# A change to a kernel

A Trainium2 kernel in raw Bass. Each change is traced through the code before it is run; then its result is given, and at the end why.

## The inputs

From the reference program:

~~~python
kernel_name = 'mk_flamingo_gated_d2_seqx_r8_d053f9'
~~~

The reference program's inputs, by name, type and shape:

~~~text
x: float32 [2, 512, 128]
ctx_1024: float32 [2, 77, 128]
g_xattn: float32 [2]
g_ffn: float32 [2]
L0_xattn_Wq: float32 [128, 512]
L0_xattn_Wkv: float32 [128, 1024]
L0_xattn_Wout: float32 [512, 128]
L0_xattn_gm: float32 [128]
L0_xattn_bm: float32 [128]
L0_xattn_gl: float32 [128]
L0_xattn_bl: float32 [128]
L0_ffn_w1: float32 [512, 128]
L0_ffn_conv_w: float32 [512, 1, 3]
L0_ffn_conv_b: float32 [512]
L0_ffn_w2: float32 [128, 512]
L1_xattn_Wq: float32 [128, 128]
L1_xattn_bq: float32 [128]
L1_xattn_Wk: float32 [128, 128]
L1_xattn_bk: float32 [128]
L1_xattn_Wv: float32 [128, 128]
L1_xattn_bv: float32 [128]
L1_xattn_Wo: float32 [128, 128]
L1_xattn_bo: float32 [128]
L1_ffn_gate_w: float32 [8, 128]
L1_ffn_wg: float32 [8, 64, 128]
L1_ffn_wu: float32 [8, 64, 128]
L1_ffn_wd: float32 [8, 128, 64]
L1_ffn_sg: float32 [64, 128]
L1_ffn_su: float32 [64, 128]
L1_ffn_sd: float32 [128, 64]
~~~

## The kernel

This version passes the check below. Parts that the changes do not touch are left out, as marked.

~~~python
from contextlib import ExitStack
import numpy as np
import concourse.bass as bass
from concourse import mybir
F32 = mybir.dt.float32
F32R = mybir.dt.float32r
BF16 = mybir.dt.bfloat16
U32 = mybir.dt.uint32
ALU = mybir.AluOpType
ACT = mybir.ActivationFunctionType
AX = mybir.AxisListType
P = 128
D = 128
B = 2
S = 512
C = 77
QT = S // P
NT = B * QT
H0, DH0 = 8, 64
IN0 = H0 * DH0
KEYS0 = S + C
KP = 5 * P
KEVEN = KEYS0 + 1
KA = 296
K0 = 512 - KA
HID = 512
HC = HID // P
H1, DH1 = 16, 8
HH = H1 // 2
E1, F1 = 8, 64
MH = E1 * F1
MT = MH + F1
EPS = 1e-5
MAGIC = float(1.5 * 2 ** 23)
SLOTS = 3
COLS = ["gl", "bl", "gm", "bm", "bq", "bqs", "bk", "bks", "bv", "gx0", "gx1", "gf0", "gf1"]
CONV_W = len(COLS)
CONV_B = CONV_W + 3 * HC
NCOL = CONV_B + HC + 1
K_ID, K_ONE, K_IOTA, K_MASK = 0, P, 2 * P, 2 * P + E1
K_CQ = K_MASK + H1
K_SQ = K_CQ + S
K_CK = K_SQ + S
K_SK = K_CK + C
NCONST = K_SK + C
def steps():
    def attention(b):
        out = []
        for h in range(H0):
            units = [("u", b, h, qt) for qt in range(QT)]
            out += units[:2]
            if h + 1 < H0:
                out += [("q", b, (h + 1) // 2)] * (h % 2) + [("k", b, h + 1)]
            if (b, h) == (0, 2):
                out += [("s", b)]
            out += units[2:3] + ([("o", b, h - 1)] if h else []) + units[3:]
        return out
    def begin(b):
        return [("x0", b), ("q", b, 0), ("k", b, 0)]
    def values(b):
        return [("v", b, j) for j in range(3)]
    def rest(b):
        out = [("o", b, H0 - 1), ("-",), ("f1", b)] + [("f2", b, c) for c in range(HC)]
        out += [("f3", b, t) for t in range(QT)] + [("f4", b, t) for t in range(QT)]
        out += [("a3", b), ("a1", b), ("a2", b)]
        out += [("a4", b, t, h) for t in range(QT) for h in range(2)] + [("-",), ("-",)]
        out += [("a6", b), ("-",), ("m1", b), ("m3", b)]
        out += [("m2", b, t) for t in range(QT)] + [("m4", b, t) for t in range(QT)]
        return out
    def spread(few, many):
        out, done = [], 0
        for n, item in enumerate(many):
            out.append(item)
            until = (n + 1) * len(few) // len(many)
            out += few[done:until]
            done = until
        return out
    few = [item for item in rest(0) if item != ("-",)]
    one, two = attention(0), attention(1)
    return (begin(0) + values(0) + one[:-3] + begin(1) + one[-3:] + two[:2] + values(1)
            + spread(few, two[2:]) + [("-",)] * 4 + rest(1))
STEPS = steps()
AT = {item: n for n, item in enumerate(STEPS) if item != ("-",)}
REAL = [item for item in STEPS if item != ("-",)]
NTH = {item: n for n, item in enumerate(REAL)}
EAGER = ("q", "k", "v", "u", "o", "a4")
def upto(item):
    return sum(x[0] == item[0] for x in REAL[:NTH[item] + 1])
def mega_kernel(nc, x, ctx, ctxT, cols, wq, wk, wv, wout, w1T, w2T, l1w, bo, wgu, wdT, const, out):
    stack = ExitStack()
    with stack:
        def sb(name, shape, dt=F32):
            return stack.enter_context(nc.sbuf_tensor(name, shape, dt))
        def sem(name):
            return stack.enter_context(nc.semaphore(name))
        slots = [stack.enter_context(nc.psum_tensor(f"slot{i}", [P, 2 * 512], F32)) for i in range(SLOTS)]
        accs = [stack.enter_context(nc.psum_tensor(f"acc{i}", [P, 512], F32)) for i in range(2)]
        X = sb("X", [P, NT, D])
        CT = sb("CT", [C, B, D])
        CTT = sb("CTT", [P, B, C])
        COL = sb("COL", [P, NCOL])
        WQ = sb("WQ", [P, IN0])
        WK = sb("WK", [P, H0, P])
        WV = sb("WV", [P, IN0])
        WOUT = sb("WOUT", [P, H0, D])
        W1 = sb("W1", [P, HID])
        W2 = sb("W2", [P, HC, D])
        L1W = sb("L1W", [P, 6, D])
        BO = sb("BO", [1, D])
        WGU = sb("WGU", [P, 2 * MT + E1])
        WD = sb("WD", [P, 5, D])
        K = sb("K", [P, NCONST])
        ident, ones = K[:, K_ID:K_ID + P], K[:, K_ONE:K_ONE + P]
        identb = sb("identb", [P, P], BF16)
        bnx = sb("bnx", [P, 4, NT, 6])
        mvx = sb("mvx", [P, 4, NT, 2])
        vex = sb("vex", [P, 4, NT])
        bnc = sb("bnc", [C, B, 6])
        mvc = sb("mvc", [C, B, 2])
        vec = sb("vec", [C, B])
        mhalf = sb("mhalf", [P, NT])
        tg = sb("tg", [P, 4])
        ws = sb("ws", [P, 2, 4])
        cw = sb("cw", [P, 3 * HC])
        g2 = sb("g2", [P, 1])
        aq = sb("aq", [P, NT, 4])
        aq2 = sb("aq2", [P, NT, 4])
        nm0 = sb("nm0", [P, SLOTS])
        sum0 = sb("sum0", [P, B, H0, QT])
        rec0 = sb("rec0", [P, B, H0, QT])
        mx1 = sb("mx1", [P, 4, HH])
        rec1 = sb("rec1", [P, NT, H1])
# ... lines 133 to 139 left out
        XN = sb("XN", [P, NT, D])
        CN = sb("CN", [C, B, D])
        LT = sb("LT", [P, B, KEVEN])
        XQT = X2T = X3T = LT[:, :, 0:S]
        Q = sb("Q", [P, 2, 2, S], F32R)
        KH = sb("KH", [P, 2, KEVEN], F32R)
        KL = sb("KL", [P, 2, KEVEN], F32R)
        V = sb("V", [P, 5, H0, 2, DH0], F32R)
        PR = sb("PR", [P, SLOTS, KP])
        PH = sb("PH", [P, 2, 5, 2 * P], F32R)
        PL = sb("PL", [P, 2, 5, 2 * P], F32R)
        OT = sb("OT", [P, 2, S])
        X1 = sb("X1", [P, NT, D])
        X2 = X
        W1Q = sb("W1Q", [P, HID])
        W2Q = sb("W2Q", [P, HC * D], BF16)
        YC = sb("YC", [P, HC, S])
        TH = sb("TH", [P, 2, S])
        QM = sb("QM", [P, 2, HID])
        QB = sb("QB", [P, 4, HID], BF16)
        QBT = sb("QBT", [P, 2, HID], BF16)
        RC = sb("RC", [P, 2, S])
        Q1 = sb("Q1", [P, S])
        K1 = sb("K1", [P, B, C])
        KBD = sb("KBD", [P, H1, C])
# ... lines 165 to 170 left out
        HB = TH
        SHT = sb("SHT", [P, QT, F1])
        HM = sb("HM", [P, QT, MT])
        HT = sb("HT", [P, 2, KP])
        Y = X
# ... lines 176 to 218 left out
        rounded = sem("rounded")
        qb_ready = sem("qb_ready")
        qbt_ready = sem("qbt_ready")
        f_done = sem("f_done")
        x2_ready = sem("x2_ready")
        x2t_ready = sem("x2t_ready")
        q1_ready = sem("q1_ready")
        kv1_ready = sem("kv1_ready")
        shifted = sem("shifted")
        exp1_ready = sem("exp1_ready")
        p1_turned = sem("p1_turned")
        pt1_ready = sem("pt1_ready")
        pv1_done = sem("pv1_done")
        a1_ready = sem("a1_ready")
        a1t_ready = sem("a1t_ready")
        ya_done = sem("ya_done")
        x3_ready = sem("x3_ready")
        x3t_ready = sem("x3t_ready")
        logits_copied = sem("logits_copied")
        logits_ready = sem("logits_ready")
        exps_ready = sem("exps_ready")
        shared_tanh = sem("shared_tanh")
        shared_ready = sem("shared_ready")
        weights_ready = sem("weights_ready")
        gate_tanh = sem("gate_tanh")
        hid_ready = sem("hid_ready")
        hidw_ready = sem("hidw_ready")
        ht_ready = sem("ht_ready")
        ym_done = sem("ym_done")
        y_ready = sem("y_ready")
        block = stack.enter_context(nc.Block())
        heads_out = [item for item in REAL if item[0] == "o"]
        def value_chunks(j):
            return [(0, 2 * j, P), (1, 2 * j + 1, P)] if j < 2 else [(0, 4, C)]
        def last_read(item):
            n = upto(item)
            return {"u": (pt_ready, n), "x0": (lt_ready, 2 * n), "v": (v_ready, 2 * n - n // 3), "q": (q_ready, 2 * n), "k": (k_ready, n),
                    "s": (wmean_ready, n), "o": (o_added, QT * n), "f1": (xqt_ready, n), "f2": (conv_done, n),
                    "f3": (rounded, n), "f4": (x2_ready, n), "a3": (kv1_ready, n), "a1": (x2t_ready, n),
                    "a2": (q1_ready, n), "a4": (a1_ready, n), "a6": (x3_ready, n), "m1": (x3t_ready, n),
                    "m3": (shared_ready, n), "m2": (hid_ready, n), "m4": (y_ready, n)}[item[0]]
        def slot(item):
            return slots[NTH[item] % SLOTS]
        def col(name):
            return COL[:, COLS.index(name):COLS.index(name) + 1]
        def walk(stages, late, ahead=None):
            for i in range(len(STEPS) + 4):
                due = [(n, f, STEPS[i - k]) for n, f in enumerate(stages) for k in range(min(i + 1, 5))
                       if i - k < len(STEPS) and STEPS[i - k] != ("-",)
                       and k == (late[n] if STEPS[i - k][0] == "u" else n)]
                if i < len(STEPS) and STEPS[i][0] not in EAGER:
                    due.sort(key=lambda d: (0, d[0]) if d[2][0] == "u" else (1, -d[0]))
                due.sort(key=lambda d: d[2][0] != "u" or d[0] != ahead)
                for n, f, item in due:
                    f(item)
        @block.sync
        def _(sp):
            xv = x.rearrange("(t p) d -> p t d", p=P)
            for b in range(B):
                sp.dma_start(X[:, b * QT:(b + 1) * QT, :], xv[:, b * QT:(b + 1) * QT, :]).then_inc(ld[f"x{b}"], 16)
            sp.dma_start(WV[:], wv).then_inc(ld["wv"], 16)
            sp.dma_start(WK[:], wk.rearrange("p (h c) -> p h c", h=H0)).then_inc(ld["wk"], 16)
            sp.dma_start(W2[:], w2T.rearrange("(c p) d -> p c d", p=P)).then_inc(ld["ffn"], 16)
            sp.dma_start(W1[:], w1T).then_inc(ld["ffn"], 16)
            sp.dma_start(WOUT[:], wout.rearrange("(h p) d -> p h d", p=P)).then_inc(ld["wout"], 16)
            sp.dma_start(L1W[:], l1w.rearrange("p (k d) -> p k d", d=D)).then_inc(ld["l1"], 16)
            sp.dma_start(BO[:], bo).then_inc(ld["l1"], 16)
            sp.dma_start(CTT[:], ctxT.rearrange("p (b c) -> p b c", b=B)).then_inc(ld["l1"], 16)
            sp.dma_start(WGU[:], wgu).then_inc(ld["moe"], 16)
            sp.dma_start(WD[:], wdT.rearrange("(c p) d -> p c d", p=P)).then_inc(ld["moe"], 16)
            ov = out.rearrange("(t p) d -> t p d", p=P)
            for t in range(NT):
                sp.wait_ge(y_ready, t + 1)
                sp.dma_start(ov[t], Y[:, t, :]).then_inc(stored, 16)
            sp.wait_ge(stored, 16 * NT)
        @block.gpsimd
        def _(pool):
            pool.memset(mhalf[:], -0.5).then_inc(pool_const, 1)
            pool.memset(LT[:, :, KEYS0:KEVEN], 0.0).then_inc(lt_pad, 1)
            pool.memset(PR[:], 0.0).then_inc(pad_ready, 1)
            pool.wait_ge(pool_const, 1)
            def rstd(n, b):
                r = slice(b * QT, (b + 1) * QT)
                pool.wait_ge(var_ready[n], b + 1)
                pool.tensor_tensor(vex[:, n, r], vex[:, n, r], mhalf[:, r], ALU.pow).then_inc(rstd_ready[n], 1)
            rstd(0, 0)
            pool.wait_ge(varc_ready, 1)
            pool.tensor_tensor(vec[:], vec[:], mhalf[0:C, 0:B], ALU.pow).then_inc(rstdc_ready, 1)
            rstd(0, 1)
            for item in REAL:
                if item[0] == "o" and item[2] == H0 - 1:
                    rstd(1, item[1])
                if item[0] == "f4" and item[2] == QT - 1:
                    rstd(2, item[1])
                if item[0] == "a6":
                    rstd(3, item[1])
                if item[0] == "m2":
                    _, b, t = item
                    m = b * QT + t
                    pool.wait_ge(weights_ready, b + 1)
                    pool.wait_ge(hid_ready, m + 1)
                    hm = HM[:, m % QT, 0:MH].rearrange("p (e f) -> p e f", e=E1)
                    pool.tensor_tensor(hm, hm, cwt[:, m, :].unsqueeze(2).broadcast_to([P, E1, F1]),
                                       ALU.mult).then_inc(hidw_ready, 1)
        @block.tensor
        def _(pe):
            def turn(dst, src, p=P):
                return pe.transpose(dst, src, ident[0:p, 0:p])
            def turn_tiles(W, b, n):
                for t in range(QT):
                    pe.wait_ge(xn_ready[n], b * QT + t + 1)
                    mm = turn(W[:, t * P:(t + 1) * P], XN[:, b * QT + t, :])
                return mm
            def front(item):
                kind, b = item[0], item[1]
                W = slot(item)
# ... lines 335 to 361 left out
                elif kind == "u":
                    _, b, h, qt = item
                    g = b * H0 + h
                    pe.wait_ge(q_ready, 2 * (g // 2 + 1))
                    pe.wait_ge(k_ready, g + 1)
# ... lines 367 to 377 left out
                elif kind == "s":
                    pe.wait_ge(wsum_ready, 2)
                    mm = pe.matmul(W[:, 0:2], ones, ws[:, 0, 0:2], start=True, stop=True)
                elif kind == "f1":
                    mm = turn_tiles(W, b, 1)
                elif kind == "f2":
                    c = item[2]
                    pe.wait_ge(xqt_ready, b + 1)
                    pe.wait_ge(w1q_ready, 1)
                    mm = pe.matmul(W[:, 0:S], W1Q[:, c * P:(c + 1) * P], XQT[:, b, :], start=True, stop=True)
                elif kind == "f3":
                    t = item[2]
                    for c in range(HC):
                        pe.wait_ge(silu_ready, upto(("f2", b, c)))
                        mm = turn(W[:, c * P:(c + 1) * P], YC[:, c, t * P:(t + 1) * P])
                elif kind == "f4":
# ... lines 394 to 396 left out
                    Wb = W[:, 0:256].bitcast(BF16)
                    for c in range(HC):
                        mm = pe.transpose(Wb[:, c * P:(c + 1) * P], QB[:, (n - 1) % 4, c * P:(c + 1) * P], identb[:])
                elif kind == "a3":
# ... lines 401 to 435 left out
                elif kind == "m4":
                    m = b * QT + item[2]
                    pe.wait_ge(hidw_ready, m + 1)
                    pe.wait_ge(shared_ready, b + 1)
                    for c in range(HC):
                        turn(W[:, c * P:(c + 1) * P], HM[:, m % QT, c * P:(c + 1) * P])
                    mm = turn(W[0:F1, 512:512 + P], HM[:, m % QT, MH:MT])
                mm.then_inc(front_done, 1)
            def back(item):
                kind, b = item[0], item[1]
                W = slot(item)
# ... lines 447 to 453 left out
                elif kind == "f4":
                    n = upto(item)
                    pe.wait_ge(qbt_ready, n)
                    pe.wait_ge(w2q_ready, 1)
                    for c in range(HC):
                        mm = pe.matmul(W[:, 512:512 + D], QBT[:, (n - 1) % 2, c * P:(c + 1) * P],
                                       W2Q[:, c * D:(c + 1) * D], start=(c == 0), stop=(c == HC - 1))
                    mm.then_inc(f_done, 1)
                elif kind == "a4":
                    n = upto(item)
                    pe.wait_ge(exp1_ready, n)
                    for h in range(HH):
                        mm = turn(W[0:C, h * P:(h + 1) * P], S1[:, (n - 1) % 3, h * C:(h + 1) * C])
                    mm.then_inc(p1_turned, 1)
                elif kind == "a6":
                    pe.wait_ge(a1t_ready, b + 1)
                    for t in range(QT):
                        o = W[:, 512 + t * D:512 + (t + 1) * D]
                        pe.matmul(o, A1T[:, t * P:(t + 1) * P], L1W[:, 5, :], start=True, stop=False)
                        mm = pe.matmul(o, ones[0:1, :], BO[:], start=False, stop=True)
                    mm.then_inc(ya_done, 1)
                elif kind == "m4":
                    n = upto(item)
                    pe.wait_ge(ht_ready, 2 * n)
                    o = W[:, 640:640 + D]
                    for c in range(HC):
                        pe.matmul(o, HT[:, (n - 1) % 2, c * P:(c + 1) * P], WD[:, c, :], start=(c == 0), stop=False)
                    pe.matmul(o, HT[0:F1, (n - 1) % 2, MH:MH + P], WD[0:F1, 4, :],
                              start=False, stop=True).then_inc(ym_done, 1)
            def tail(item):
                kind, b = item[0], item[1]
                if kind == "u" and item[3] % 2:
                    _, b, h, qt = item
                    n, g = upto(item), b * H0 + h
                    pe.wait_ge(v_ready, 5 * (b + 1))
                    pe.wait_ge(pt_ready, n)
                    if qt == 1 and g >= 2:
                        pe.wait_ge(ot_ready, g - 1)
                    o = accs[g % 2][:, (qt - 1) * P:(qt + 1) * P]
                    s = (n // 2 - 1) % 2
                    for c in range(5):
                        r = P if c < 4 else C
                        v = V[0:r, c, h, :, :].rearrange("p k d -> p (k d)")
                        pe.matmul(o, v, PH[0:r, s, c, :], start=(c == 0), stop=False)
                        mm = pe.matmul(o, v, PL[0:r, s, c, :], start=False, stop=(c == 4))
                    mm.then_inc(pv_done, 1)
                elif kind == "a4":
                    _, b, t, h = item
                    n = upto(item)
                    pe.wait_ge(pt1_ready, n)
                    for e in range(HH):
                        he = h * HH + e
                        mm = pe.matmul(slot(item)[:, e * (DH1 + 1):(e + 1) * (DH1 + 1)],
                                       PT1[:, (n - 1) % 2, e * P:(e + 1) * P], V1[:, b, he, :], start=True, stop=True)
                    mm.then_inc(pv1_done, 1)
            walk((front, back, tail), (0, 2, 3), ahead=1)
        @block.scalar
        def _(act):
            act.dma_start(K[:], const).then_inc(ld["const"], 16)
            act.dma_start(COL[:], cols).then_inc(ld["cols"], 16)
            act.dma_start(CT[:], ctx.rearrange("(b c) d -> c b d", b=B)).then_inc(ld["ctx"], 16)
            act.dma_start(WQ[:], wq).then_inc(ld["wq"], 16)
            act.wait_ge(ld["cols"], 16)
            act.activation(tg[:], COL[:, COLS.index("gx0"):COLS.index("gx0") + 4], ACT.Tanh).then_inc(gates_ready, 1)
            def first(item):
                kind, b = item[0], item[1]
                W, n = slot(item), upto(item)
                if kind == "u":
                    act.wait_ge(max_ready, n)
                    if n == 1:
                        act.wait_ge(pad_ready, 1)
                    if n > SLOTS:
                        act.wait_ge(prob_turned, n - SLOTS)
                    s, qt = (n - 1) % SLOTS, item[3]
                    act.activation(PR[:, s, 0:KEYS0], W[:, K0:K0 + KEYS0], ACT.Exp, bias=nm0[:, s:s + 1],
                                   accum_out=sum0[:, b, item[2], qt:qt + 1]).then_inc(prob_ready, 1)
                    return
                if kind in ("o", "s", "a2", "a3"):
                    return
                act.wait_ge(front_done, NTH[item] + 1)
                if kind == "x0":
                    act.activation(LT[:, b, 0:S], W[:, 0:S], ACT.Identity, bias=col("bl"),
                                   scale=col("gl")).then_inc(lt_ready, 1)
                    act.activation(LT[:, b, S:KEYS0], W[:, S:KEYS0], ACT.Identity, bias=col("bm"),
                                   scale=col("gm")).then_inc(lt_ready, 1)
                elif kind == "v":
                    if b == 1:
                        act.wait_ge(pv_done, 2 * H0)
                    for n2, c, r in value_chunks(item[2]):
                        act.activation(V[0:r, c, :, 0, :], W[0:r, n2 * 512:n2 * 512 + 512], ACT.Copy).then_inc(v_upper, 1)
                elif kind == "q":
                    if n > 2:
                        act.wait_ge(prob_turned, 8 * (n - 2))
                    for e in range(2):
                        r = slice(e * DH0, (e + 1) * DH0)
                        act.activation(Q[r, (n - 1) % 2, e, :], W[r, 0:S], ACT.Copy,
                                       scale=float(DH0) ** 0.5).then_inc(q_upper, 1)
                elif kind == "k":
                    if n > 2:
                        act.wait_ge(prob_turned, QT * (n - 2))
                    act.activation(KH[:, (n - 1) % 2, :], W[:, K0:K0 + KEVEN], ACT.Copy).then_inc(k_upper, 1)
                elif kind == "f1":
                    act.activation(XQT[:, b, :], W[:, 0:S], ACT.Copy).then_inc(xqt_ready, 1)
                elif kind == "f2":
                    c = item[2]
                    act.wait_ge(conv_scaled, 1)
# ... lines 560 to 583 left out
                elif kind == "m3":
                    act.wait_ge(logits_copied, n)
                    act.activation(SHT[:], W[:, :].rearrange("p (t c) -> p t c", t=QT)[:, :, 0:F1], ACT.Tanh,
                                   scale=0.5).then_inc(shared_tanh, 1)
                    act.wait_ge(logits_ready, n)
                    r = slice(b * QT, (b + 1) * QT)
                    act.activation(lg[:, r, :], lg[:, r, :], ACT.Exp).then_inc(exps_ready, 1)
                elif kind == "m2":
                    if n > 2:
                        act.wait_ge(hid_ready, n - 2)
                    act.activation(HB[:, (n - 1) % 2, :], W[:, 0:MH], ACT.Tanh, scale=0.5).then_inc(gate_tanh, 1)
                elif kind == "m4":
                    if n > 2:
                        act.wait_ge(ym_done, n - 2)
                    act.activation(HT[:, (n - 1) % 2, 0:MH], W[:, 0:MH], ACT.Copy).then_inc(ht_ready, 1)
                    act.activation(HT[0:F1, (n - 1) % 2, MH:MH + P], W[0:F1, MH:MH + P],
                                   ACT.Copy).then_inc(ht_ready, 1)
            def second(item):
                kind, b = item[0], item[1]
                W, n = slot(item), upto(item)
                if kind == "u":
                    act.wait_ge(prob_turned, n)
                    if n > 4:
                        act.wait_ge(pv_done, (n - 1) // 2 - 1)
                    qt = item[3]
                    act.activation(PH[:, (n - 1) // 2 % 2, :, qt % 2 * P:(qt % 2 + 1) * P], W[:, 0:KP],
                                   ACT.Copy).then_inc(pt_upper, 1)
                elif kind == "f2":
                    c = item[2]
                    act.wait_ge(conv_done, n)
                    if n > 2:
                        act.wait_ge(silu_ready, n - 2)
                    act.activation(TH[:, (n - 1) % 2, :], YC[:, c, :], ACT.Tanh, scale=0.5).then_inc(tanh_done, 1)
                elif kind == "a4":
                    act.wait_ge(p1_turned, n)
                    if n > 2:
                        act.wait_ge(pv1_done, n - 2)
                    act.activation(PT1[:, (n - 1) % 2, :], W[0:C, :], ACT.Copy).then_inc(pt1_ready, 1)
            def third(item):
                if item[0] == "u" and item[3] == QT - 1:
                    n = upto(item) // QT
                    act.wait_ge(pv_done, 2 * n)
                    if n > 2:
                        act.wait_ge(front_done, NTH[heads_out[n - 3]] + 1)
                    act.activation(OT[:, (n - 1) % 2, :], accs[(n - 1) % 2][:, :], ACT.Copy).then_inc(ot_ready, 1)
            walk((first, second, third), (1, 2, 4))
        @block.vector
        def _(dve):
            steps_done = [0]
            def link(ins):
                steps_done[0] += 1
                ins.then_inc(dve_step, 1)
                dve.wait_ge(dve_step, steps_done[0])
            def link_all(instructions):
                for ins in instructions:
                    steps_done[0] += 1
                    ins.then_inc(dve_step, 1)
                dve.wait_ge(dve_step, steps_done[0])
            def stats(n, src, m):
                link(dve.bn_stats(bnx[:, n, m, :], src[:, m, :]))
                return dve.bn_aggr(mvx[:, n, m, :], bnx[:, n, m, :])
            def all_stats(n, src, b):
                tiles = range(b * QT, (b + 1) * QT)
                link_all([dve.bn_stats(bnx[:, n, m, :], src[:, m, :]) for m in tiles])
                link_all([dve.bn_aggr(mvx[:, n, m, :], bnx[:, n, m, :]) for m in tiles])
            def variance(n, b, twice=False):
                r = slice(b * QT, (b + 1) * QT)
                s1, s2 = (1.0 + EPS, EPS * EPS) if twice else (1.0, EPS)
                dve.tensor_scalar(vex[:, n, r], mvx[:, n, r, 1], s1, s2, ALU.mult, ALU.add).then_inc(var_ready[n], 1)
            def normalise(n, src, m, out, signal):
                return dve.tensor_scalar(out, src[:, m, :], mvx[:, n, m, 0:1], vex[:, n, m:m + 1],
                                         ALU.subtract, ALU.mult).then_inc(signal, 1)
            dve.wait_ge(ld["x0"], 16)
            link_all([dve.bn_stats(bnx[:, 0, m, :], X[:, m, :]) for m in range(QT)])
            link_all([dve.bn_aggr(mvx[:, 0, m, :], bnx[:, 0, m, :]) for m in range(QT)])
            variance(0, 0, twice=True)
            dve.wait_ge(ld["ctx"], 16)
            link_all([dve.bn_stats(bnc[:, b, :], CT[:, b, :]) for b in range(B)])
            link_all([dve.bn_aggr(mvc[:, b, :], bnc[:, b, :]) for b in range(B)])
            dve.tensor_scalar(vec[:], mvc[:, :, 1], EPS, None, ALU.add).then_inc(varc_ready, 1)
            dve.wait_ge(rstd_ready[0], 1)
            for m in range(QT):
                normalise(0, X, m, XN[:, m, :], xn_ready[0])
            dve.wait_ge(rstdc_ready, 1)
            for b in range(B):
                dve.tensor_scalar(CN[:, b, :], CT[:, b, :], mvc[:, b, 0:1], vec[:, b:b + 1],
                                  ALU.subtract, ALU.mult).then_inc(cn_ready, 1)
            dve.wait_ge(ld["x1"], 16)
            link_all([dve.bn_stats(bnx[:, 0, m, :], X[:, m, :]) for m in range(QT, NT)])
            link_all([dve.bn_aggr(mvx[:, 0, m, :], bnx[:, 0, m, :]) for m in range(QT, NT)])
            variance(0, 1, twice=True)
            def first(item):
                kind, b = item[0], item[1]
                W, n = slot(item), upto(item)
                r = slice(b * QT, (b + 1) * QT)
                if kind in ("x0", "f1", "f4", "a1", "a6", "m1", "m4"):
                    return
                dve.wait_ge(front_done, NTH[item] + 1)
                if kind == "v":
                    for n2, c, rows in value_chunks(item[2]):
                        dve.wait_ge(v_upper, 5 * b + c + 1)
                        hi = V[0:rows, c, :, 0, :].bitcast(F32)
                        w = W[0:rows, n2 * 512:n2 * 512 + 512].rearrange("p (h d) -> p h d", h=H0)
                        dve.tensor_tensor(V[0:rows, c, :, 1, :], w, hi, ALU.subtract).then_inc(v_ready, 1)
                elif kind == "q":
# ... lines 689 to 704 left out
                elif kind == "o":
# ... lines 706 to 709 left out
                    dve.wait_ge(gates_ready, 1)
                    link(dve.tensor_scalar(rec, rec, tg[:, 0:1], None, ALU.mult))
                    if n > 1:
                        dve.wait_ge(o_added, QT * (n - 1))
                    for t in range(QT):
                        m = b * QT + t
                        dve.scalar_tensor_tensor(out=X1[:, m, :], in0=W[:, t * D:(t + 1) * D], scalar=rec[:, t:t + 1],
                                                 in1=(X1 if h else X)[:, m, :], op0=ALU.mult,
                                                 op1=ALU.add).then_inc(o_added, 1)
                    if h == H0 - 1:
                        dve.wait_ge(o_added, QT * n)
                        all_stats(1, X1, b)
                        variance(1, b)
                elif kind == "s":
# ... lines 724 to 728 left out
                    link_all([dve.tensor_scalar(w, w, ws[:, 1, 2 + k:3 + k], MAGIC, ALU.mult, ALU.add)
                              for k, w in enumerate((W1[:], w2f))])
                    link_all([dve.tensor_scalar(w, w, MAGIC, 1.0, ALU.subtract, ALU.min) for w in (W1[:], w2f)])
                    dve.tensor_scalar(W1Q[:], W1[:], -1.0, None, ALU.max).then_inc(w1q_ready, 1)
                    dve.tensor_scalar(W2Q[:], w2f, -1.0, None, ALU.max).then_inc(w2q_ready, 1)
                    dve.tensor_scalar(cw[:], COL[:, CONV_W:CONV_W + 3 * HC], ws[:, 1, 0:1], None,
                                      ALU.mult).then_inc(conv_scaled, 1)
                    dve.wait_ge(gates_ready, 1)
                    link(dve.tensor_tensor(g2[:], tg[:, 2:3], ws[:, 1, 1:2], ALU.mult))
                elif kind == "f2":
                    c = item[2]
                    y = YC[:, c, :]
# ... lines 741 to 745 left out
                elif kind == "f3":
# ... lines 747 to 750 left out
                    link(dve.reciprocal(a[:, 1:2], a[:, 0:1]))
                    dve.tensor_scalar(a[:, 2:3], a[:, 1:2], 127.0 / 2, None, ALU.mult).then_inc(scale_ready, 1)
                    link(dve.tensor_scalar(a[:, 3:4], a[:, 0:1], 1.0 / 127, g2[:, 0:1], ALU.mult, ALU.mult))
                elif kind == "a3":
# ... lines 755 to 757 left out
                    link_all([dve.scalar_tensor_tensor(out=RC[:, k, 0:C], in0=W[:, k * P:k * P + C],
                                                       scalar=col(("bk", "bks")[k]), in1=K[:, o:o + C],
                                                       op0=ALU.add, op1=ALU.mult) for k, o in enumerate((K_CK, K_SK))])
                    link(dve.tensor_tensor(K1[:, b, :], RC[:, 0, 0:C], RC[:, 1, 0:C], ALU.add))
                    dve.tensor_tensor(KBD[:], K1[:, b, :].unsqueeze(1).broadcast_to([P, H1, C]),
                                      K[:, K_MASK:K_MASK + H1].unsqueeze(2).broadcast_to([P, H1, C]),
                                      ALU.mult).then_inc(kv1_ready, 1)
                elif kind == "a2":
                    link_all([dve.scalar_tensor_tensor(out=RC[:, k, :], in0=W[:, k * S:(k + 1) * S],
                                                       scalar=col(("bq", "bqs")[k]), in1=K[:, o:o + S],
                                                       op0=ALU.add, op1=ALU.mult) for k, o in enumerate((K_CQ, K_SQ))])
                    dve.tensor_tensor(Q1[:, :], RC[:, 0, :], RC[:, 1, :], ALU.add).then_inc(q1_ready, 1)
                elif kind == "a4":
# ... lines 771 to 807 left out
                elif kind == "m2":
# ... lines 809 to 812 left out
                    dve.tensor_tensor(HM[:, m % QT, 0:MH], HM[:, m % QT, 0:MH], W[:, MH:2 * MH], ALU.mult).then_inc(hid_ready, 1)
            def second(item):
                kind, b = item[0], item[1]
                W, n = slot(item), upto(item)
                if kind == "x0" and b == 0:
                    dve.wait_ge(rstd_ready[0], 2)
                    for m in range(QT, NT):
                        normalise(0, X, m, XN[:, m, :], xn_ready[0])
                    dve.wait_ge(ld["const"], 16)
                    dve.tensor_copy(identb[:], ident).then_inc(identb_ready, 1)
                elif kind == "k" and n == 3:
                    dve.wait_ge(ld["ffn"], 32)
                    dve.tensor_reduce(ws[:, 0, 0:1], W1[:], AX.X, ALU.add,
# ... lines 826 to 828 left out
                elif kind == "u":
# ... lines 830 to 832 left out
                    dve.tensor_tensor(PL[:, s, :, cols2], W[:, 0:KP].rearrange("p (c q) -> p c q", c=5),
                                      PH[:, s, :, cols2].bitcast(F32), ALU.subtract).then_inc(pt_ready, 1)
                elif kind == "f2":
                    c = item[2]
                    dve.wait_ge(tanh_done, n)
                    dve.scalar_tensor_tensor(out=YC[:, c, :], in0=TH[:, (n - 1) % 2, :], scalar=1.0,
                                             in1=YC[:, c, :], op0=ALU.add, op1=ALU.mult).then_inc(silu_ready, 1)
                elif kind == "f3":
                    dve.wait_ge(rounded, n)
                    if n > 4:
                        dve.wait_ge(qbt_ready, n - 4)
                    dve.tensor_scalar(QB[:, (n - 1) % 4, :], QM[:, (n - 1) % 2, :], MAGIC, None,
                                      ALU.subtract).then_inc(qb_ready, 1)
                elif kind == "f4":
# ... lines 847 to 860 left out
                    dve.wait_ge(x3_ready, n)
                    all_stats(3, X3, b)
                    variance(3, b)
                elif kind == "m4":
                    m = b * QT + item[2]
                    dve.wait_ge(ym_done, n)
                    dve.scalar_tensor_tensor(out=Y[:, m, :], in0=W[:, 640:640 + D], scalar=tg[:, 3:4],
                                             in1=X3[:, m, :], op0=ALU.mult, op1=ALU.add).then_inc(y_ready, 1)
            def third(item):
                kind, b = item[0], item[1]
                n = upto(item)
                tiles = range(b * QT, (b + 1) * QT)
                r = slice(b * QT, (b + 1) * QT)
                if kind == "o" and item[2] == H0 - 1:
                    dve.wait_ge(rstd_ready[1], b + 1)
                    link_all([dve.tensor_scalar(XN[:, m, :], X1[:, m, :], mvx[:, 1, m, 0:1], vex[:, 1, m:m + 1],
                                                ALU.subtract, ALU.mult) for m in tiles])
                    xn = XN[:, r, :]
                    link(dve.tensor_reduce(aq[:, r, 0], xn, AX.X, ALU.max, apply_absolute_value=True))
                    link(dve.tensor_scalar(aq[:, r, 0], aq[:, r, 0], 1e-5, None, ALU.max))
                    link(dve.reciprocal(aq[:, r, 1], aq[:, r, 0]))
                    link_all([dve.tensor_scalar(aq[:, r, 2], aq[:, r, 1], 127.0, None, ALU.mult),
                              dve.tensor_scalar(aq[:, r, 3], aq[:, r, 0], 1.0 / 127, None, ALU.mult)])
                    link_all([dve.tensor_scalar(XN[:, m, :], XN[:, m, :], aq[:, m, 2:3], MAGIC,
                                                ALU.mult, ALU.add) for m in tiles])
                    for m in tiles:
                        dve.tensor_scalar(XN[:, m, :], XN[:, m, :], MAGIC, aq[:, m, 3:4],
                                          ALU.subtract, ALU.mult).then_inc(xn_ready[1], 1)
                elif kind == "f4" and item[2] == QT - 1:
                    dve.wait_ge(rstd_ready[2], b + 1)
                    for m in tiles:
                        normalise(2, X2, m, XN[:, m, :], xn_ready[2])
                elif kind == "a4":
                    m, h = b * QT + item[2], item[3]
                    dve.wait_ge(pv1_done, n)
                    o = slot(item)[:, 0:HH * (DH1 + 1)].rearrange("p (h d) -> p h d", h=HH)
                    rec = rec1[:, m, h * HH:(h + 1) * HH]
                    link(dve.reciprocal(rec, o[:, :, DH1]))
                    dve.tensor_tensor(A1[:, item[2], h * HH * DH1:(h + 1) * HH * DH1].rearrange("p (h d) -> p h d", h=HH),
                                      o[:, :, 0:DH1], rec.unsqueeze(2).broadcast_to([P, HH, DH1]),
                                      ALU.mult).then_inc(a1_ready, 1)
                elif kind == "a6":
                    dve.wait_ge(rstd_ready[3], b + 1)
                    for m in tiles:
                        normalise(3, X3, m, XN[:, m, :], xn_ready[3])
            walk((first, second, third), (0, 2, 3))
def constants():
    k = np.zeros((P, NCONST), np.float32)
    k[:, K_ID:K_ID + P] = np.eye(P)
    k[:, K_ONE:K_ONE + P] = 1.0
    k[:, K_IOTA:K_IOTA + E1] = np.arange(E1)
    k[:, K_MASK:K_MASK + H1] = np.arange(P)[:, None] // DH1 == np.arange(H1)[None]
    inv_freq = (1.0 / 10000.0 ** (np.arange(0, DH1, 2, dtype=np.float32) / np.float32(DH1))).astype(np.float32)
    half = DH1 // 2
    row = np.arange(P) % DH1
    sign = np.where(row < half, -1.0, 1.0).astype(np.float32)[:, None]
    for n, cos, sin in ((S, K_CQ, K_SQ), (C, K_CK, K_SK)):
        t = np.arange(n, dtype=np.float32) / np.float32(n)
        angle = ((np.float32(10.0) * t)[None, :] * inv_freq[row % half][:, None]).astype(np.float32)
        k[:, cos:cos + n] = np.cos(angle)
        k[:, sin:sin + n] = np.sin(angle) * sign
    return k
def kernel(**inputs):
    import concourse.bacc as bacc
    from concourse.bass_utils import run_bass_kernel_spmd
    a = {n: np.asarray(v) for n, v in inputs.items()}
    swap = np.arange(P) // DH1 * DH1 + (np.arange(P) + DH1 // 2) % DH1
    l1 = {n: a[f"L1_xattn_{n}"] for n in ("Wq", "Wk", "Wv", "Wo", "bq", "bk", "bv", "bo")}
    row = {"gl": a["L0_xattn_gl"], "bl": a["L0_xattn_bl"], "gm": a["L0_xattn_gm"], "bm": a["L0_xattn_bm"],
           "bq": l1["bq"], "bqs": l1["bq"][swap], "bk": l1["bk"], "bks": l1["bk"][swap], "bv": l1["bv"]}
    for n, src, i in (("gx0", "g_xattn", 0), ("gx1", "g_xattn", 1), ("gf0", "g_ffn", 0), ("gf1", "g_ffn", 1)):
        row[n] = np.broadcast_to(a[src][i], (P,))
    cols = np.concatenate([
        np.stack([row[n] for n in COLS], 1),
        a["L0_ffn_conv_w"].reshape(HC, P, 3).transpose(1, 0, 2).reshape(P, 3 * HC),
        a["L0_ffn_conv_b"].reshape(HC, P).T,
        np.full((P, 1), MAGIC, np.float32)], 1)
    ffn = {n: a[f"L1_ffn_{n}"] for n in ("gate_w", "wg", "wu", "wd", "sg", "su", "sd")}
    arrays = {
        "x": a["x"].reshape(NT * P, D), "ctx": a["ctx_1024"].reshape(B * C, D),
        "ctxT": a["ctx_1024"].transpose(2, 0, 1).reshape(D, B * C), "cols": cols,
        "wq": a["L0_xattn_Wq"],
        "wk": np.repeat(a["L0_xattn_Wkv"][:, :IN0].reshape(D, H0, 1, DH0), 2, 2).reshape(D, H0 * P),
        "wv": a["L0_xattn_Wkv"][:, IN0:],
        "wout": np.repeat(a["L0_xattn_Wout"].reshape(H0, 1, DH0, D), 2, 1).reshape(H0 * P, D),
        "w1T": a["L0_ffn_w1"].T, "w2T": a["L0_ffn_w2"].T,
        "l1w": np.concatenate([l1["Wq"].T, l1["Wq"][swap].T, l1["Wk"].T, l1["Wk"][swap].T,
                               l1["Wv"].T, l1["Wo"].T], 1),
        "bo": l1["bo"].reshape(1, D),
        "wgu": np.concatenate([ffn["wg"].reshape(MH, D).T, ffn["wu"].reshape(MH, D).T,
                               ffn["sg"].T, ffn["su"].T, ffn["gate_w"].T], 1),
# ... lines 952 to 957 left out
    args = [nc.dram_tensor(n, v.shape, mybir.dt.from_np(v.dtype), kind="ExternalInput").ap()
            for n, v in arrays.items()]
    args.append(nc.dram_tensor("out_0", (NT * P, D), F32, kind="ExternalOutput").ap())
# ... lines 961 to 964 left out
~~~

## The check

Each version is built for the chip and then run in the instruction-level simulator with its race detector on. The run must end, and the outputs must be finite and agree with the reference within bounds. A version can fail by a data race, a semaphore race, a deadlock, NaN or inf, wrong values, a read of memory that it has not written, or a refusal by the build. The simulator fills memory that was never written with NaN and refuses most reads of bytes that still belong to an earlier tile. The race detector takes semaphore waits and drains, with what follows from them, as order. Queue order serves between TensorE's matmuls and transposes, except in the row-tile case below; on another engine it does not order a compute instruction's write after an earlier compute instruction's read, whatever the distance. It also counts as data races, when nothing orders them, two engines on one PSUM bank and 32-partition quadrant, reads included; two matmuls from different row tiles of one tiling mode into one bank and quadrant; and two Pool instructions in which different Q7 cores both read or both write the same 16 partitions, the cores being counted from each operand's start partition. A wait on an engine's compute instruction covers its earlier compute instructions. Most reads of SBUF or PSUM bytes last written under another tensor's name are refused, padding included.

## Change 1, to the kernel above

~~~diff
--- before.py
+++ after.py
@@ -78,12 +78,13 @@
     few = [item for item in rest(0) if item != ("-",)]
     one, two = attention(0), attention(1)
     return (begin(0) + values(0) + one[:-3] + begin(1) + one[-3:] + two[:2] + values(1)
-            + spread(few, two[2:]) + [("-",)] * 4 + rest(1))
+            + spread(few, two[2:]) + [("-",)] * 5 + rest(1))
 STEPS = steps()
 AT = {item: n for n, item in enumerate(STEPS) if item != ("-",)}
 REAL = [item for item in STEPS if item != ("-",)]
 NTH = {item: n for n, item in enumerate(REAL)}
 EAGER = ("q", "k", "v", "u", "o", "a4")
+LATE = ("q", "k", "o", "v")
 def upto(item):
     return sum(x[0] == item[0] for x in REAL[:NTH[item] + 1])
 def mega_kernel(nc, x, ctx, ctxT, cols, wq, wk, wv, wout, w1T, w2T, l1w, bo, wgu, wdT, const, out):
@@ -261,11 +262,17 @@
             return slots[NTH[item] % SLOTS]
         def col(name):
             return COL[:, COLS.index(name):COLS.index(name) + 1]
-        def walk(stages, late, ahead=None):
-            for i in range(len(STEPS) + 4):
-                due = [(n, f, STEPS[i - k]) for n, f in enumerate(stages) for k in range(min(i + 1, 5))
-                       if i - k < len(STEPS) and STEPS[i - k] != ("-",)
-                       and k == (late[n] if STEPS[i - k][0] == "u" else n)]
+        def walk(stages, late, shift, ahead=None):
+            for i in range(len(STEPS) + 5):
+                due = []
+                for n, f in enumerate(stages):
+                    for k in range(min(i + 1, 6)):
+                        if i - k >= len(STEPS) or STEPS[i - k] == ("-",):
+                            continue
+                        item = STEPS[i - k]
+                        lag = late[n] if item[0] == "u" else n + shift * (item[0] in LATE)
+                        if k == lag:
+                            due.append((n, f, item))
                 if i < len(STEPS) and STEPS[i][0] not in EAGER:
                     due.sort(key=lambda d: (0, d[0]) if d[2][0] == "u" else (1, -d[0]))
                 due.sort(key=lambda d: d[2][0] != "u" or d[0] != ahead)
@@ -506,7 +513,7 @@
                         mm = pe.matmul(slot(item)[:, e * (DH1 + 1):(e + 1) * (DH1 + 1)],
                                        PT1[:, (n - 1) % 2, e * P:(e + 1) * P], V1[:, b, he, :], start=True, stop=True)
                     mm.then_inc(pv1_done, 1)
-            walk((front, back, tail), (0, 2, 3), ahead=1)
+            walk((front, back, tail), (0, 2, 3), 0, ahead=1)
         @block.scalar
         def _(act):
             act.dma_start(K[:], const).then_inc(ld["const"], 16)
@@ -626,7 +633,7 @@
                     if n > 2:
                         act.wait_ge(front_done, NTH[heads_out[n - 3]] + 1)
                     act.activation(OT[:, (n - 1) % 2, :], accs[(n - 1) % 2][:, :], ACT.Copy).then_inc(ot_ready, 1)
-            walk((first, second, third), (1, 2, 4))
+            walk((first, second, third), (1, 2, 4), 1, ahead=1)
         @block.vector
         def _(dve):
             steps_done = [0]
@@ -903,7 +910,7 @@
                     dve.wait_ge(rstd_ready[3], b + 1)
                     for m in tiles:
                         normalise(3, X3, m, XN[:, m, :], xn_ready[3])
-            walk((first, second, third), (0, 2, 3))
+            walk((first, second, third), (1, 2, 2), 1)
 def constants():
     k = np.zeros((P, NCONST), np.float32)
     k[:, K_ID:K_ID + P] = np.eye(P)
~~~

### Trace

1. The diff, hunk by hunk:
- `steps()`: the four `("-",)` before `rest(1)` become five; `LATE = ("q", "k", "o", "v")` is new.
- `walk`: a `shift` argument. The lag is `late[n]` for "u", otherwise `n + shift * (item[0] in LATE)`. Lags up to 5 are scanned, over `len(STEPS) + 5` steps.
- PE: `(0, 2, 3), 0, ahead=1`, so its lags are unchanged.
- ACT: `(1, 2, 4), 1, ahead=1`. Late kinds move back one step, and the PH copy of a "u" goes to the front of its step.
- DVE: `(1, 2, 2), 1`. The "u" lags become 1, 2, 2, and the late kinds run at 1, 2, 3.
- No buffer, bank, shape or semaphore is added. Only the issue order on ACT and DVE changes.

2. Does the scan drop any item? The largest lag is 4 (ACT third of "u"), and `range(min(i + 1, 6))` covers 0 to 5. The last item is reached with `i` up to `len(STEPS) + 4`. Nothing is lost.

3. Steady "u" loop, with u at step j:
- PE front is at j and DVE first (max) at j+1.
- ACT exp is at j+1, PE back at j+2 and ACT PH copy at j+2.
- DVE PL is at j+2 and PE tail at j+3.

On ACT at step j+1, `ahead=1` puts the PH copy of the unit at j-1 before the exp of the unit at j. That copy needs PE back at PE step j+1, which is also first in its PE step. That back needs the exp of j-1, issued at ACT step j. No cycle arises among units alone.

4. Slot reuse. An item three places on needs its predecessor's `last_read`. For a unit at j this is `pt_ready` at DVE step j+2, and PE asks at about j+3. For "k", "q", "v" and "o" the first stage is now at j+1, still before j+3. The exact wait in `front` lies in left-out lines. The printed lags leave room for it.

5. The late kinds also have later stages. Which ones have a DVE `third`? Only `kind == "o" and item[2] == H0 - 1`. It normalises X1 into XN and issues the only increments of `xn_ready[1]`: `ALU.subtract, ALU.mult).then_inc(xn_ready[1], 1)`. Its lag was 2 and is now 2 + 1 = 3. The consumer is PE front of "f1": `mm = turn_tiles(W, b, 1)`, with `pe.wait_ge(xn_ready[n], b * QT + t + 1)`. How far is "f1" from that "o"?

6. For b=1 `rest` keeps `("o",1,7), ("-",), ("f1",1)`, but for b=0 `few` drops the "-" items and `spread` places the rest.
- `few` holds 1 + 1 + 4 + 4 + 4 + 3 + 8 + 1 + 2 + 4 + 4 = 36 items.
- `attention(1)` holds 32 u + 3 q + 7 k + 7 o = 49, so `two[2:]` has 47.
- `two[2:]` begins k(1,1), u(1,0,2), u(1,0,3), u(1,1,0), u(1,1,1), q(1,1).
- `until` = (n+1)·36//47 gives 0, 1, 2, 3, 3, 4.

The resulting sequence is k(1,1), u(1,0,2), o(0,7), u(1,0,3), f1(0), u(1,1,0), f2(0,0), u(1,1,1), ... Let o(0,7) be at step s. Then u(1,0,3) is at s+1, f1(0) at s+2 and u(1,1,0) at s+3.

7. PE at step s+2. The due items are front(f1), back of STEPS[s] (only "u" takes lag 2 there, and this is an "o"), and the stages of earlier items. Back of u(1,0,3) has lag 2, so it belongs to PE step s+3. PE therefore waits in front(f1) for `xn_ready[1] >= 1` before it can issue back(u(1,0,3)).

8. DVE before and after the change.
- Old: third(o(0,7)) was due at s+2. STEPS[s+2] is f1, not EAGER, so the sort placed "u" entries first. No "u" second was due there, since STEPS[s] is the "o", so XN was produced without needing PE step s+3.
- New: third(o(0,7)) is due at s+3. Also due there, in stage order, are second(f1), which does nothing, and second(u(1,0,3)) at lag 2. STEPS[s+3] is u(1,1,0), which is EAGER, so the first sort is skipped. With `ahead=None` the last sort has key True for every entry and is stable. Stage 1 stays before stage 2, so second(u(1,0,3)) is issued before third(o(0,7)).

9. Can second(u(1,0,3)) finish without PE step s+3? It subtracts `PH[:, s, :, cols2]` from `W[:, 0:KP]`, the turned probabilities. Its own wait is in left-out lines, but the passing code must order it after ACT's PH copy, which increments `pt_upper`. That copy does `act.wait_ge(prob_turned, n)`. The turn is PE's back stage for this unit (its body is left out; lag 2 and `ahead=1` fit only that). Being at PE step s+3, it stands behind front(f1).

10. The loop closes:
- PE front(f1) waits on `xn_ready[1]`.
- DVE third(o(0,7)) is queued behind second(u(1,0,3)).
- That waits on ACT's PH copy, which waits on `prob_turned`.
- `prob_turned` needs PE back(u(1,0,3)), queued behind front(f1).

Each engine issues its block in program order, and no other instruction increments `xn_ready[1]`. `ahead=1` on PE reorders only inside one step, so it does not move back(u) ahead of step s+2.

11. Remaining places. For b=1 "-" stands at s+1, so no unit sits there and third(o(1,7)) has nothing circular before it. The fifth "-" lets stages from batch 1's units drain. XN for b=0 in "f4" and "a6" keeps its lags, since neither is in LATE. V, Q and K consumers wait on counted semaphores (`v_ready`, `q_ready`, `k_ready`), and late first stages at lag 1 precede DVE's and ACT's waits on later units. No unordered access shows up in the printed lines.

12. Weighing: the circular wait of step 10 depends only on program order, so every schedule meets it, when batch 0's feed-forward starts inside batch 1's attention. Nothing found earlier would fail first. The forecast is that the run stops with the engines waiting on each other.

Verdict before the run: it deadlocks (chance of passing: 4 in 100).

### Result

The version deadlocked.

~~~text
DeadlockException: Deadlock detected!
simulate(): machine quiescent with 28 timeline(s) still parked — deadlock:
  core 0 I-1028: parked on SemWait { wait: SyncWait { sync_type: semaphore, id: 128, ant_name: Some("xn_ready1"), wait_mode: sem_ge_imm, wait_value: Some(1), wait_reg: None }, receive_overhead_ns: 29 }
  core 0 I-2859: parked on SemWait { wait: SyncWait { sync_type: semaphore, id: 116, ant_name: Some("front_done"), wait_mode: sem_ge_imm, wait_value: Some(69), wait_reg: None }, receive_overhead_ns: 8 }
  core 0 I-3786: parked on SemWait { wait: SyncWait { sync_type: semaphore, id: 142, ant_name: Some("pt_upper"), wait_mode: sem_ge_imm, wait_value: Some(36), wait_reg: None }, receive_overhead_ns: 7 }
[cut]
~~~

## Trying a fix

Step 10 found this loop. The wait on `xn_ready1` for 1 is PE's in front(f1); `front_done` 69 is f1's own, as `NTH` is 68; `pt_upper` 36 is DVE's in second(u(1,0,3)), unit 32 + 4. The message is cut. Only the third stage's shift is at fault.

~~~diff
--- before.py
+++ after.py
@@ -271,5 +271,5 @@
                             continue
                         item = STEPS[i - k]
-                        lag = late[n] if item[0] == "u" else n + shift * (item[0] in LATE)
+                        lag = late[n] if item[0] == "u" else n + shift * (item[0] in LATE and n < 2)
                         if k == lag:
                             due.append((n, f, item))
~~~

third(o(0,7)) returns to s+2, one step after first(o(0,7)) and ahead of second(u(1,0,3)) at s+3. At s+2 it follows only first(u(1,0,3)), whose scores PE issued at s+1, so front(f1) is released. For batch 1 it again meets f1 at lag 2. No buffer or count changes. The remaining risk is a race or a second loop later in the interleaved feed-forward, where left-out waits matter; the printed lags show none. Chance of passing: 85 in 100.

The patched version passed the check.

The run confirms that `n < 2` cures the loop: `third` of o(0,7) is issued ahead of the unit work it stood behind. Only that stage gives up the shift, since no other late kind has a `third` with work; `first` and `second` keep it. That DVE's `second` for a unit waits on `pt_upper` rests on a left-out line. The patched version was not run on a chip.

## Why change 1 failed

The rule is that an engine issues its instructions in order, so a producer queued behind a wait which needs work queued behind its own consumer never runs. It comes from the code and from the hangs page of the Trainium skill, on unsatisfiable waits. Before the change, lag 2 on DVE issued XN's producer one step ahead of the next unit's `second`. A chip would hang too (not run).

The trace in hindsight. The forecast was right. Step 8 decided it: `third` of o(0,7) at s+3, behind `second` of u(1,0,3); steps 6 and 7 supplied the positions, and the recount gives 36 and 47 items and the same order. Step 10 omits one link: ACT does not reach the PH copy's `prob_turned` wait, because f1's `first`, at lag 0, parks it earlier on `front_done`. Step 9 inferred DVE's wait and the PE's turn from left-out lines; the message bears out a wait on `pt_upper`, while the turn's body remains unseen. Step 4's slot wait and step 11's all-clear also rested on unseen or briefly treated lines. The failing run tested them only as far as f1 of batch 0, the 69th item; the patched version passed with the other lags unchanged. The fifth `"-"` is not what drains batch 1's units, as step 11 has it: the last unit's stages end at lag 4, which m4(0,3) and four idle steps already cover.

To carry over. When a software pipeline's stage lag grows on one engine, place the producer stage and its consumer on each engine's step list, including where idle steps are filtered out, and check that nothing queued before the producer needs work queued behind the consumer's wait.
